# A change to a kernel

A Trainium2 kernel in raw Bass. Each change is traced through the code before it is run; then its result is given, and at the end why.

## The inputs

From the reference program:

~~~python
kernel_name = 'mk_flamingo_gated_d4_seqx_r8_f4e1b5'
~~~

The reference program's inputs, by name, type and shape:

~~~text
x: float32 [128, 64, 128]
ctx_1024: float32 [128, 64, 128]
mask_1x1xSxS2_ik0: int32 [1, 1, 64, 64]
mask_BxS2_bf0: bool [128, 64]
g_xattn: float32 [4]
g_ffn: float32 [4]
L0_ffn_in_proj_w: float32 [384, 128]
L0_ffn_in_proj_b: float32 [384]
L0_ffn_out_proj_w: float32 [128, 128]
L0_ffn_out_proj_b: float32 [128]
L0_ffn_ln1_g: float32 [128]
L0_ffn_ln1_b: float32 [128]
L0_ffn_ln2_g: float32 [128]
L0_ffn_ln2_b: float32 [128]
L0_ffn_wg: float32 [128, 8]
L0_ffn_w1: float32 [8, 128, 512]
L0_ffn_b1: float32 [8, 512]
L0_ffn_w2: float32 [8, 512, 128]
L0_ffn_b2: float32 [8, 128]
L1_xattn_w_sim: float32 [384]
L1_xattn_b_sim: float32 [1]
L1_xattn_W_qv: float32 [512, 128]
L1_xattn_b_qv: float32 [128]
L1_ffn_Wg: float32 [16, 128]
L1_ffn_W1: float32 [16, 128, 128]
L1_ffn_b1: float32 [16, 128]
L1_ffn_W2: float32 [16, 128, 128]
L1_ffn_b2: float32 [16, 128]
L1_ffn_W3: float32 [16, 128, 128]
L1_ffn_b3: float32 [16, 128]
L2_xattn_w_q: float32 [128, 128]
L2_xattn_b_q: float32 [128]
L2_xattn_w_k: float32 [128, 128]
L2_xattn_b_k: float32 [128]
L2_xattn_w_v: float32 [128, 128]
L2_xattn_b_v: float32 [128]
L2_xattn_w_o: float32 [128, 128]
L2_xattn_b_o: float32 [128]
L2_ffn_gamma: float32 [128]
L2_ffn_beta: float32 [128]
L2_ffn_router_w: float32 [8, 128]
L2_ffn_W1: float32 [8, 128, 512]
L2_ffn_W2: float32 [8, 512, 128]
L3_xattn_Wq: float32 [128, 128]
L3_xattn_bq: float32 [128]
L3_xattn_Wk: float32 [128, 128]
L3_xattn_bk: float32 [128]
L3_xattn_Wv: float32 [128, 128]
L3_xattn_bv: float32 [128]
L3_xattn_Wo: float32 [128, 128]
L3_xattn_bo: float32 [128]
L3_xattn_ln1_g: float32 [128]
L3_xattn_ln1_b: float32 [128]
L3_xattn_W1: float32 [128, 512]
L3_xattn_b1: float32 [512]
L3_xattn_W2: float32 [512, 128]
L3_xattn_b2: float32 [128]
L3_xattn_ln2_g: float32 [128]
L3_xattn_ln2_b: float32 [128]
L3_ffn_Wq: float32 [128, 128]
L3_ffn_routers: float32 [255, 128]
L3_ffn_leaf_keys: float32 [256, 128]
L3_ffn_leaf_values: float32 [256, 128]
L3_ffn_Wout_w: float32 [128, 128]
L3_ffn_Wout_b: float32 [128]
~~~

## The kernel

This version passes the check below. Parts that the changes do not touch are left out, as marked.

~~~python
from contextlib import ExitStack
import numpy as np
import concourse.bass as bass
from concourse import mybir
F32 = mybir.dt.float32
F32R = mybir.dt.float32r
U8 = mybir.dt.uint8
I32 = mybir.dt.int32
ALU = mybir.AluOpType
ACT = mybir.ActivationFunctionType
AX = mybir.AxisListType
P = 128
B, S, D = 128, 64, 128
TOKENS = B * S
TILES = TOKENS // P
G = 4
GROUPS = TILES // G
N = G * P
# ... lines 19 to 28 left out
FFN = 512
LEAVES = 256
BIG = 3.4028234e38
def reuse(eng, sem, value):
    if not (isinstance(value, int) and value <= 0):
        eng.wait_ge(sem, value)
# ... lines 35 to 37 left out
def over_groups(front, main, eng):
    front(0, 0)
    main(0, 0, lambda *parts: front(1, 1, *parts))
    main(1, 1, lambda *parts: front(2, 0, *parts))
    with eng.Fori(1, GROUPS // 2 - 1) as pair:
        main(pair * 2, 0, lambda *parts: front(pair * 2 + 1, 1, *parts))
        main(pair * 2 + 1, 1, lambda *parts: front(pair * 2 + 2, 0, *parts))
    main(GROUPS - 2, 0, lambda *parts: front(GROUPS - 1, 1, *parts))
    main(GROUPS - 1, 1, lambda *parts: None)
# ... lines 47 to 62 left out
def each_group(step, eng):
    step(0, 0)
    step(1, 1)
    with eng.Fori(1, GROUPS // 2) as pair:
        step(pair * 2, 0)
        step(pair * 2 + 1, 1)
# ... lines 69 to 76 left out
        self.bank = [ctx.enter_context(nc.psum_tensor(f"bank{k}", [P, 512], F32)) for k in range(8)]
# ... lines 78 to 88 left out
    def sem(self, what):
        self.sems.append(self.nc.alloc_semaphore(f"{self.name}_{what}"))
        return self.sems[-1]
    def sb(self, what, shape, dt=F32):
        return self.ctx.enter_context(self.nc.sbuf_tensor(f"{self.name}_{what}", shape, dt))
class LayerNorm:
# ... lines 95 to 99 left out
        self.rstd = ph.sb(f"{what}_rstd", [P, G])
# ... lines 101 to 110 left out
    def pool_rstd(self, pool, i):
        wait_apart(pool, self.var_done, i * G + G, self.chip.passed["pool"])
        pool.tensor_scalar(self.var_eps[:, :], self.mv[:, :, 1], LN_EPS, None, ALU.add).then_inc(self.eps_added, 1)
        pool.wait_ge(self.eps_added, i + 1)
        pool.tensor_tensor(self.rstd[:, :], self.var_eps[:, :], self.chip.neg_half[:, :], ALU.pow)\
            .then_inc(self.rstd_done, 1)
# ... lines 117 to 135 left out
def constants(chip):
    nc, dram = chip.nc, chip.dram
    with Phase(chip, "const") as ph:
        loaded, gates, filled = ph.sem("loaded"), ph.sem("gates"), ph.sem("filled")
# ... lines 140 to 154 left out
def l0_mix(chip):
    nc, dram, x_all, bank = chip.nc, chip.dram, chip.x_all, chip.bank
    with Phase(chip, "l0mix") as ph:
        ln = LayerNorm(ph, "ln")
# ... lines 159 to 206 left out
                def front(i, h):
                    wait_apart(v, loaded[h], loads(i, h, 2), chip.passed["v"])
                    ln.vector_stats(v, i, lambda t: tile_of(x_all, i, t))
                def main(i, h, nxt):
                    ln.vector_apply(v, i, lambda t: tile_of(x_all, i, t), xn[:, h], xn_done)
                    nxt()
                    v.wait_ge(r_done, i + 1)
                    v.wait_ge(xn_done, i * G + G)
                    v.tensor_tensor(scaled[:, :], xn[:, h].rearrange("p t d -> p (t d)"), bank[h][:, :], ALU.mult)\
                        .then_inc(scaled_done, 1)
                    reuse(v, stored[h], loads(i - 2, h))
                    v.wait_ge(scaled_done, i + 1)
                    v.scalar_tensor_tensor(out=x_out[:, h], in0=scaled[:, :].rearrange("p (t d) -> p t d", t=G),
                                           scalar=tanh_g, in1=group_of(x_all, i), op0=ALU.mult, op1=ALU.add)\
                        .then_inc(out_done, 1)
                over_groups(front, main, v)
def l0_attention(chip, y1_all, logits):
    nc, dram, x_all, bank, ident = chip.nc, chip.dram, chip.x_all, chip.bank, chip.ident
    H, HD0 = L0_HEADS, L0_HD
    scale = HD0 ** -0.5
    with Phase(chip, "l0att") as ph:
# ... lines 228 to 259 left out
            def main(i, h, nxt):
                for s in range(G):
                    slot(i, h, s)
                    if s in parts:
                        nxt(*parts[s])
            over_lagging(front, main, eng, 3)
        with nc.Block() as block:
# ... lines 267 to 276 left out
            def _(pool):
                pool.wait_ge(w_in, 9 * DMA)
                def rstd(i, h):
                    ln0.pool_rstd(pool, i)
# ... lines 281 to 296 left out
                def front(i, h, *parts):
                    rstd(0, 0)
                    rstd(1, 1)
# ... lines 300 to 311 left out
            def _(pe):
# ... lines 313 to 335 left out
                def turn(i, t):
# ... lines 337 to 369 left out
                def front(i, h, *parts):
                    for part in parts or (turn_z, make_qk, make_v):
                        part(i, h)
# ... lines 373 to 383 left out
            def _(act):
                act.wait_ge(w_in, 9 * DMA)
                act.wait_ge(consts_done, 2)
                def z_out(i, h):
                    act.wait_ge(z_turned, i + 1)
                    act.activation(z_t[:, h], bank[6][:, :], ACT.Identity).then_inc(z_t_done, 1)
# ... lines 390 to 393 left out
                def k_parts(i, h, heads):
                    act.wait_ge(k_made, i + 1)
                    reuse(act, scored, (i - 1) * G)
                    for n in heads:
                        act.activation(k_heads[:, h, :, n, :], bank[6][:, :].rearrange("p (t m) -> p t m", t=G),
                                       ACT.Identity, bias=k_bias[:, n:n + 1], scale=of_head[:, n:n + 1]).then_inc(k_out, 1)
# ... lines 400 to 403 left out
                def exp(i, t):
                    act.wait_ge(topped, i * G + t + 1)
                    reuse(act, p_turned, (i - 1) * G + t + 1)
                    for n in range(H):
                        act.activation(probs[:, t, n, :], bank[t % 2][:, n * P:(n + 1) * P], ACT.Exp,
                                       bias=neg_top[:, t, n:n + 1], accum_out=sums[:, t, n:n + 1]).then_inc(exped, 1)
# ... lines 410 to 414 left out
                def o_out(i, h):
                    act.wait_ge(o_made, i * G + G)
                    reuse(act, proj_done, i - 1)
                    act.activation(o_t[:, h], bank[4][:, :], ACT.Identity).then_inc(o_t_done, 1)
                def y1_out(i, h):
                    act.wait_ge(y1_turned, i + 1)
                    reuse(act, stored[h], loads(i - 2, h))
                    act.activation(y1_t[:, h], bank[3][:, :], ACT.Identity).then_inc(y1_t_done, 1)
# ... lines 423 to 426 left out
                def front(i, h, *parts):
                    for part in parts or (z_out, k_first, q_part, k_last):
                        part(i, h)
# ... lines 430 to 482 left out
                def front(i, h, *parts):
                    if parts:
                        value_rows(i, h)
                    else:
                        for g in range(2):
                            stats(g, g)
                            apply(g, g)
                        value_rows(i, h)
# ... lines 491 to 505 left out
    nc, dram, bank = chip.nc, chip.dram, chip.bank
    E = L0_E
# ... lines 508 to 566 left out
def l0_experts(chip, y1_all, weight):
    nc, dram, x_all, bank, ident = chip.nc, chip.dram, chip.x_all, chip.bank, chip.ident
    E, C = L0_E, L0_FF // P
    with Phase(chip, "l0moe") as ph:
        ln = LayerNorm(ph, "ln")
        w1_t, w2 = ph.sb("w1_t", [P, E, C, D]), ph.sb("w2", [P, E, C, D])
        b1, b1_wide, b2 = ph.sb("b1", [P, E, C]), ph.sb("b1_wide", [P, E * C * E + 8]), ph.sb("b2", [E, D])
# ... lines 574 to 576 left out
        w_now, w_t = ph.sb("w_now", [P, 2, G, E]), ph.sb("w_t", [E, 2, N])
        acc, normed = ph.sb("acc", [P, 2, G, D]), ph.sb("normed", [P, G, D])
# ... lines 579 to 581 left out
        w_now_done, w_turned, w_t_done, biased = (ph.sem("w_now"), ph.sem("w_turned"), ph.sem("w_t"), ph.sem("biased"))
        made, used, acc_done = ph.sem("made"), ph.sem("used"), ph.sem("acc")
# ... lines 584 to 588 left out
        with nc.Block() as block:
# ... lines 590 to 611 left out
            def _(pe):
# ... lines 613 to 623 left out
                def step(i, h):
# ... lines 625 to 629 left out
                    pe.wait_ge(w_t_done, i + 1)
# ... lines 631 to 633 left out
                    mm.then_inc(biased, 1)
# ... lines 635 to 644 left out
            def _(act):
                def step(i, h):
                    act.wait_ge(w_turned, i + 1)
                    act.activation(w_t[:, h], bank[6][0:E, :], ACT.Identity).then_inc(w_t_done, 1)
                each_group(step, act)
            @block.vector
            def _(v):
                v.wait_ge(w_in, 6 * DMA)
                v.wait_ge(b1_zero, 1)
                v.tensor_copy(b1_wide[:, 0:E * (C * E + 1)].rearrange("p (e r) -> p e r", e=E)[:, :, 0:C * E]
                              .rearrange("p e (c k) -> p e c k", c=C)[:, :, :, 0], b1[:, :, :]).then_inc(b1_spread, 1)
# ... lines 656 to 661 left out
                v.tensor_tensor(b12[:, :], bank[2][0:E, 0:D], b2[:, :], ALU.add).then_inc(merged_out, 1)
                def front(i, h):
                    v.tensor_scalar(w_now[:, h], weight[:, bass.ds(i * G, G), :], 1.0, None, ALU.mult)\
                        .then_inc(w_now_done, 1)
                def main(i, h, nxt):
                    nxt()
                    for t in range(G):
                        v.wait_ge(made, i * G + t + 1)
                        for e in range(E):
                            if e:
                                v.wait_ge(used, i * G * E + t * E + e)
# ... lines 673 to 676 left out
                            mm.then_inc(used, 1)
                    v.wait_ge(used, (i + 1) * G * E)
                    v.wait_ge(biased, i + 1)
# ... lines 680 to 692 left out
def l1_mix(chip):
    nc, dram, x_all, bank, ident = chip.nc, chip.dram, chip.x_all, chip.bank, chip.ident
    with Phase(chip, "l1mix") as ph:
        ln = LayerNorm(ph, "ln")
# ... lines 697 to 707 left out
        hq_t, ehq_t, ehc_t = ph.sb("hq_t", [P, N]), ph.sb("ehq_t", [P, N]), ph.sb("ehc_t", [P, N])
        out = ph.sb("out", [P, N])
# ... lines 710 to 721 left out
        feats_done, mixed, biased, x_done = ph.sem("feats"), ph.sem("mixed"), ph.sem("biased"), ph.sem("x")
# ... lines 723 to 726 left out
        with nc.Block() as block:
            @block.sync
            def _(sp):
# ... lines 730 to 737 left out
                each_group(step, sp)
            @block.gpsimd
            def _(pool):
                pool.memset(attn[:, :, :, :], 0.0).then_inc(zeroed, 1)
                each_group(lambda i, h: ln.pool_rstd(pool, i), pool)
            @block.tensor
            def _(pe):
                pe.wait_ge(w_in, 5 * DMA)
                def front(i, h):
                    pe.wait_ge(e_done, i * G + G)
                    reuse(pe, e_t_done, i)
                    transposes(pe, bank[0], [e[:, h, t, :] for t in range(G)], ident).then_inc(e_turned, 1)
                def main(i, h, nxt):
# ... lines 751 to 781 left out
                    nxt()
# ... lines 783 to 789 left out
                over_groups(front, main, pe)
            @block.scalar
            def _(act):
                def front(i, h):
                    act.wait_ge(e_turned, i + 1)
                    act.activation(e_t[:, h], bank[0][:, :], ACT.Identity).then_inc(e_t_done, 1)
                def main(i, h, nxt):
                    act.wait_ge(shifted, i + 1)
                    act.activation(sim[:, :, :], sim[:, :, :], ACT.Exp).then_inc(exped, 1)
                    act.wait_ge(pick_shifted, i + 1)
                    act.activation(pick[:, :, :], pick[:, :, :], ACT.Exp).then_inc(pick_exped, 1)
                    act.wait_ge(attn_turned, i + 1)
                    act.activation(attn_t[:, :], bank[3][:, :], ACT.Identity).then_inc(attn_t_done, 1)
                    act.wait_ge(hq_done, i + 1)
                    act.activation(hq_t[:, :], bank[4][:, :], ACT.Identity).then_inc(hq_out, 1)
                    nxt()
                over_groups(front, main, act)
            @block.vector
            def _(v):
                v.wait_ge(w_in, 5 * DMA)
                v.wait_ge(zeroed, 1)
                def front(i, h):
                    ln.vector_stats(v, i, lambda t: tile_of(x_all, i, t))
                    ln.vector_apply(v, i, lambda t: tile_of(x_all, i, t), e[:, h], e_done)
# ... lines 814 to 817 left out
                def main(i, h, nxt):
# ... lines 819 to 843 left out
                    nxt()
# ... lines 845 to 862 left out
                    v.tensor_tensor(tiles(out[:, :]), tiles(bank[7][:, :]),
                                    bqv[:, :].unsqueeze(1).to_broadcast([P, G, D]), ALU.add).then_inc(biased, 1)
                    v.wait_ge(biased, i + 1)
                    v.scalar_tensor_tensor(out=group_of(x_all, i), in0=tiles(out[:, :]), scalar=tanh_g,
                                           in1=group_of(x_all, i), op0=ALU.mult, op1=ALU.add).then_inc(x_done, 1)
                over_groups(front, main, v)
def l1_ffn(chip):
    nc, dram, x_all, bank, ident = chip.nc, chip.dram, chip.x_all, chip.bank, chip.ident
    E, EG, PER = L1_E, L1_GROUPS, L1_E // L1_GROUPS
    with Phase(chip, "l1ffn") as ph:
        ln = LayerNorm(ph, "ln")
        w1, w3, w2 = ph.sb("w1", [P, E, P]), ph.sb("w3", [P, E, P]), ph.sb("w2", [P, E, D])
        wg, b1, b3, b2 = ph.sb("wg", [P, E]), ph.sb("b1", [P, E]), ph.sb("b3", [P, E]), ph.sb("b2", [E, D])
        earlier = ph.sb("earlier", [P, EG, EG])
        w13_high, w13_low = (ph.sb(n, [P, 2, E, P], F32R) for n in ("w13_high", "w13_low"))
        z, z_t = ph.sb("z", [P, G, D]), ph.sb("z_t", [P, N])
        z_high, z_low = ph.sb("z_high", [P, 2, N], F32R), ph.sb("z_low", [P, 2, N], F32R)
        gate, kept = ph.sb("gate", [P, G, E]), ph.sb("kept", [P, G, E])
        gtop, above, tied = ph.sb("gtop", [P, G, EG]), ph.sb("above", [P, G * EG, EG]), ph.sb("tied", [P, G * EG, EG])
        rank, gsel = ph.sb("rank", [P, G * EG]), ph.sb("gsel", [P, G * EG])
        best8, sel, tie = ph.sb("best8", [P, G, 8]), ph.sb("sel", [P, G, E]), ph.sb("tie", [P, G, E])
        n_above, tie_no = ph.sb("n_above", [P, G]), ph.sb("tie_no", [P, G, E])
# ... lines 885 to 891 stand in the diff
        w_high_done, w_low_done = ph.sem("w_high"), ph.sem("w_low")
# ... lines 893 to 899 stand in the diff
        STEPS = sum(PARTS)
        with nc.Block() as block:
            @block.sync
            def _(sp):
                for dst, name in ((wg[:, :], "l1_wg"), (b1[:, :], "l1_b1"), (b3[:, :], "l1_b3"), (b2[:, :], "l1_b2"),
                                  (earlier[:, :, :], "earlier4"), (w1[:, :, :], "l1_w1"), (w3[:, :, :], "l1_w3"),
                                  (w2[:, :, :], "l1_w2")):
                    sp.dma_start(dst, dram[name]).then_inc(w_in, DMA)
# ... lines 908 to 914 stand in the diff
                def turn(i, h):
                    pe.wait_ge(z_done, i * G + G)
                    reuse(pe, w_t_done, i)
                    transposes(pe, bank[0], [z[:, t, :] for t in range(G)], ident).then_inc(z_turned, 1)
                def router(i, h):
                    pe.wait_ge(z_t_done, i + 1)
                    for t in range(G):
                        for b in range(2):
                            r = slice(b * S, (b + 1) * S)
                            mm = pe.matmul(bank[7][r, t * E:(t + 1) * E], z_t[:, t * P + b * S:t * P + (b + 1) * S],
                                           wg[:, :], start=True, stop=True)
                    mm.then_inc(gated, 1)
                def weights(i, h):
                    pe.wait_ge(route, (i + 1) * STEPS)
                    pe.wait_ge(z_low_done, i + 1)
                    for t in range(G):
# ... lines 931 to 938 stand in the diff
                        pe.wait_ge(z_low_done, i + 1)
                    pe.wait_ge(w_low_done, e // 4 * 2 + 2)
                    z_parts = (z_high[:, h], z_low[:, h])
# ... lines 942 to 948 stand in the diff
                    k = e % 2
# ... lines 950 to 963 stand in the diff
                                nxt(part)
                    pe.wait_ge(w_t_done, i + 1)
                    reuse(pe, used, i * (E + 1) + E - 1)
                    for t in range(G):
                        mm = pe.matmul(bank[5][:, t * D:(t + 1) * D], w_t[:, h, t * P:(t + 1) * P], b2[:, :],
                                       start=True, stop=True)
                    mm.then_inc(made_y, 1)
                over_groups(front, main, pe)
            @block.scalar
            def _(act):
                act.wait_ge(w_in, 8 * DMA)
                for e in range(0, E, 4):
                    for k, source in enumerate((w1, w3)):
                        act.activation(w13_high[:, k, e:e + 4, :], source[:, e:e + 4, :], ACT.Identity).then_inc(w_high_done, 1)
                def z_out(i, h):
                    act.wait_ge(z_turned, i + 1)
                    reuse(act, gated, i)
                    act.activation(z_t[:, :], bank[0][:, :], ACT.Identity).then_inc(z_t_done, 1)
                    act.activation(z_high[:, h], bank[0][:, :], ACT.Identity).then_inc(z_high_done, 1)
                def gates(i, h):
                    act.wait_ge(gated, i + 1)
                    act.activation(gate[:, :, :].rearrange("p t e -> p (t e)"), bank[7][:, 0:G * E], ACT.Sigmoid)\
                        .then_inc(gate_done, 1)
                def weights_out(i, h):
# ... lines 988 to 1004 stand in the diff
                v.wait_ge(w_in, 8 * DMA)
                v.wait_ge(ones_set, 1)
                for e in range(0, E, 4):
# ... lines 1008 to 1011 left out
                def norm(i, h):
                    ln.vector_stats(v, i, lambda t: tile_of(x_all, i, t))
                    ln.vector_apply(v, i, lambda t: tile_of(x_all, i, t), z, z_done)
                def z_rest(i, h):
                    v.wait_ge(z_high_done, i + 1)
                    reuse(v, made3, (i - 1) * E)
                    v.tensor_tensor(z_low[:, h], bank[0][:, :], z_high[:, h].bitcast(F32), ALU.subtract)\
                        .then_inc(z_low_done, 1)
                at = steps = 0
# ... lines 1021 to 1024 left out
                def settled():
                    v.wait_ge(route, at + steps)
                def choose_groups(i, h):
                    nonlocal at, steps
                    at, steps = i * STEPS, 0
# ... lines 1030 to 1050 left out
                def choose_experts(i, h):
                    nonlocal at, steps
                    at, steps = i * STEPS, PARTS[0]
# ... lines 1054 to 1062 left out
                    wait_apart(v, route, at + steps, chip.passed["v"])
# ... lines 1064 to 1077 left out
                def weigh(i, h):
                    nonlocal at, steps
                    at, steps = i * STEPS, PARTS[0] + PARTS[1]
# ... lines 1081 to 1095 left out
                    step(v.scalar_tensor_tensor(out=w[:, h], in0=sel[:, :, :], scalar=ROUTE_SCALE,
                                                in1=wsum[:, :].unsqueeze(2).to_broadcast([P, G, E]),
                                                op0=ALU.mult, op1=ALU.mult))
                    assert steps == STEPS
# ... lines 1100 to 1111 stand in the diff
                    for t in range(G):
                        y = bank[5 + e % 2][:, t * D:(t + 1) * D]
                        if e:
                            mm = v.scalar_tensor_tensor(out=acc[:, t, :], in0=y, scalar=w[:, h, t, e:e + 1],
                                                        in1=acc[:, t, :], op0=ALU.mult, op1=ALU.add)
                        else:
# ... lines 1118 to 1127 stand in the diff
                                nxt(part)
                    v.wait_ge(made_y, (i + 1) * (E + 1))
                    v.wait_ge(used, i * (E + 1) + E)
                    v.tensor_tensor(acc[:, :, :].rearrange("p t d -> p (t d)"), acc[:, :, :]
                                    .rearrange("p t d -> p (t d)"), bank[5][:, :], ALU.add).then_inc(used, 1)
                    v.wait_ge(used, (i + 1) * (E + 1))
                    v.scalar_tensor_tensor(out=group_of(x_all, i), in0=acc[:, :, :], scalar=tanh_g,
                                           in1=group_of(x_all, i), op0=ALU.mult, op1=ALU.add).then_inc(x_done, 1)
                over_groups(front, main, v)
UNITS = 2 * G
def over_slots(front, slot, parts, eng):
    def main(i, h, nxt):
        for s in range(UNITS):
            slot(i, h, s)
            if s in parts:
                nxt(*parts[s])
# ... lines 1144 to 1146 left out
def cross_attention(chip, name, gate, masked_scores, after):
    nc, dram, x_all, bank, ident = chip.nc, chip.dram, chip.x_all, chip.bank, chip.ident
# ... lines 1149 to 1153 left out
    with Phase(chip, name) as ph:
        ln = LayerNorm(ph, "ln")
# ... lines 1156 to 1158 left out
        ctx_t = ph.sb("ctx_t", [P, 2, N])
        z, z_t = ph.sb("z", [P, 2, G, D]), ph.sb("z_t", [P, N])
# ... lines 1161 to 1163 left out
        rsum, o, o_t = ph.sb("rsum", [P, 2, 2 * HP, 2]), ph.sb("o", [P, G, D]), ph.sb("o_t", [P, N])
# ... lines 1165 to 1181 left out
        with nc.Block() as block:
            @block.sync
            def _(sp):
# ... lines 1185 to 1194 left out
                each_group(step, sp)
            @block.gpsimd
            def _(pool):
# ... lines 1198 to 1202 left out
                def rstd(i, h):
                    ln.pool_rstd(pool, i)
# ... lines 1205 to 1209 left out
                def front(i, h, *parts):
                    for part in parts or (rstd,):
                        part(i, h)
                def slot(i, h, s):
                    unit_ago(i, s, 0, shift)
                    if s == 6:
                        ago(i, 1, lambda g: tail.pool_rstd(pool, g))
# ... lines 1217 to 1219 left out
                over_slots(front, slot, {1: (rstd,)}, pool)
            @block.tensor
            def _(pe):
                pe.wait_ge(w_in, 9 * DMA)
                def halves_of(dst, w, src, done):
                    moving = src.rearrange("p (t b s) -> p t b s", t=G, b=2)
                    for b in range(2):
                        for f in range(F):
                            mm = pe.matmul(dst[half_rows(b), f * N // 2:(f + 1) * N // 2],
# ... lines 1229 to 1258 left out
                def turn(i, u):
# ... lines 1260 to 1279 left out
                def front(i, h, *parts):
                    for part in parts or (make_k, turn_z, make_q, make_v):
                        part(i, h)
# ... lines 1283 to 1291 left out
                def slot(i, h, s):
                    unit_ago(i, s, 0, lambda g, u: scores(g, h, u))
                    unit_ago(i, s, TURN, turn)
# ... lines 1295 to 1301 left out
            def _(act):
# ... lines 1303 to 1305 left out
                def z_out(i, h):
                    act.wait_ge(z_turned, i + 1)
                    act.activation(z_t[:, :], bank[6][:, :], ACT.Identity).then_inc(z_t_done, 1)
                def q_parts(i, h):
                    act.wait_ge(q_made, i + 1)
                    reuse(act, scored, (i - 1) * U)
                    for b in range(2):
                        for f in range(F):
                            r = half_rows(b)
                            act.activation(q_blocks[r, h, f, :, b * S:(b + 1) * S],
                                           bank[6][r, f * N // 2:(f + 1) * N // 2].rearrange("p (t s) -> p t s", t=G),
                                           ACT.Identity, bias=q_bias[r, f:f + 1], scale=scale).then_inc(q_out, 1)
# ... lines 1318 to 1331 left out
                def turned(i, u):
                    act.wait_ge(p_turned, i * U + u + 1)
                    reuse(act, pv_done, i * U + u - 1)
                    act.activation(probs_t[:, u % 2].rearrange("p a q -> p (a q)"), bank[2 + u % 2][:, :],
                                   ACT.Identity).then_inc(p_t_done, 1)
                def front(i, h, *parts):
                    for part in parts or (*k_at, z_out, q_parts):
                        part(i, h)
                def o_out(i):
                    act.wait_ge(o_turned, i + 1)
                    act.activation(o_t[:, :], bank[5][:, :], ACT.Identity).then_inc(o_t_done, 1)
# ... lines 1343 to 1382 left out
                def front(i, h, *parts):
                    for part in parts or (stats, apply, value_rows, table):
                        part(i, h)
# ... lines 1386 to 1455 left out
class AddToX:
    def __init__(self, ph, chip, bias):
        self.chip, self.bias, self.x_done = chip, bias, ph.sem("x")
# ... lines 1459 to 1466 left out
    def pool_rstd(self, pool, i):
        pass
# ... lines 1469 to 1474 left out
    def vector(self, v, i, out, tanh_g):
        x = self.chip.x_all
        v.scalar_tensor_tensor(out=group_of(x, i), in0=out[:, :, :], scalar=tanh_g, in1=group_of(x, i),
                               op0=ALU.mult, op1=ALU.add).then_inc(self.x_done, 1)
def l2_ffn(chip):
    nc, dram, x_all, bank, ident = chip.nc, chip.dram, chip.x_all, chip.bank, chip.ident
    E, C = L2_E, L2_H // P
    with Phase(chip, "l2ffn") as ph:
        ln, ln2 = LayerNorm(ph, "ln"), LayerNorm(ph, "ln2")
        w1, w2 = ph.sb("w1", [P, E, L2_H]), ph.sb("w2", [P, E, C, D])
# ... lines 1485 to 1493 left out
        hid, acc = ph.sb("hid", [P, 2, C, N]), ph.sb("acc", [P, G, D])
# ... lines 1495 to 1500 left out
        made_h, hid_done, made_y, used, x_done = (ph.sem("made_h"), ph.sem("hid"), ph.sem("made_y"), ph.sem("used"),
                                                  ph.sem("x"))
        tanh_g = chip.tanh_g[:, 6:7]
        PARTS = (2, 5 + 2 * G, 5)
        STEPS = sum(PARTS)
        row = lambda ap: ap[:, :].unsqueeze(1).to_broadcast([P, G, D])
        with nc.Block() as block:
# ... lines 1508 to 1520 left out
            def _(pe):
                pe.wait_ge(w_in, 5 * DMA)
                def turn(i, h):
# ... lines 1524 to 1526 left out
                def router(i, h):
# ... lines 1528 to 1535 left out
                def front(i, h, *parts):
                    for part in parts or (turn, router):
                        part(i, h)
                def hidden(i, h, e):
                    if e == 0:
                        pe.wait_ge(z_low_done, i + 1)
                    pe.wait_ge(w1_low_done, e + 1)
                    for c in range(C):
                        use = (i * E + e) * C + c
                        col = slice(c * P, (c + 1) * P)
                        reuse(pe, hid_done, use - 3)
                        split_product(pe, bank[1 + c][:, :], (w1_high[:, e, col], w1_low[:, e, col]),
                                      (z_high[:, h], z_low[:, h])).then_inc(made_h, 1)
                def outputs(i, h, e):
                    pe.wait_ge(hid_done, (i * E + e + 1) * C)
# ... lines 1551 to 1556 left out
                    mm.then_inc(made_y, 1)
                def main(i, h, nxt):
                    hidden(i, h, 0)
                    for e in range(E):
                        if e + 1 < E:
                            hidden(i, h, e + 1)
                        outputs(i, h, e)
                        for at, part in ((3, turn), (4, router)):
                            if e == at:
                                nxt(part)
                over_groups(front, main, pe)
            @block.scalar
            def _(act):
                act.wait_ge(w_in, 5 * DMA)
                for e in range(E):
                    act.activation(w1_high[:, e], w1[:, e], ACT.Identity).then_inc(w1_high_done, 1)
                def z_out(i, h):
                    act.wait_ge(z_turned, i + 1)
                    reuse(act, gated, i)
                    act.activation(z_t[:, :], bank[0][:, :], ACT.Identity).then_inc(z_t_done, 1)
                    act.activation(z_high[:, h], bank[0][:, :], ACT.Identity).then_inc(z_high_done, 1)
# ... lines 1578 to 1580 left out
                def front(i, h, *parts):
                    for part in parts or (z_out, exps):
                        part(i, h)
                def main(i, h, nxt):
                    for e in range(E):
                        for c in range(C):
                            act.wait_ge(made_h, (i * E + e) * C + c + 1)
                            if c == 0:
                                reuse(act, made_y, i * E + e - 1)
                            act.activation(hid[:, e % 2, c], bank[1 + c][:, :], ACT.Silu).then_inc(hid_done, 1)
                        for at, part in ((4, z_out), (5, exps)):
                            if e == at:
                                nxt(part)
                over_groups(front, main, act)
            @block.vector
            def _(v):
# ... lines 1597 to 1602 left out
                at = steps = 0
# ... lines 1604 to 1607 left out
                def settled():
                    v.wait_ge(route, at + steps)
# ... lines 1610 to 1625 left out
                def shift(i, h):
                    nonlocal at, steps
                    at, steps = i * STEPS, 0
# ... lines 1629 to 1634 left out
                def choose(i, h):
                    nonlocal at, steps
                    at, steps = i * STEPS, PARTS[0]
# ... lines 1638 to 1651 left out
                def weigh(i, h):
                    nonlocal at, steps
                    at, steps = i * STEPS, PARTS[0] + PARTS[1]
# ... lines 1655 to 1667 left out
                def front(i, h, *parts):
                    for part in parts or (norm, norm_again, z_rest, shift, choose, weigh):
                        part(i, h)
                def main(i, h, nxt):
                    for e in range(E):
                        v.wait_ge(made_y, i * E + e + 1)
# ... lines 1674 to 1676 left out
                        else:
                            v.wait_ge(used, i * E + e)
# ... lines 1679 to 1682 left out
                        mm.then_inc(used, 1)
# ... lines 1684 to 1686 left out
                    v.wait_ge(used, (i + 1) * E)
                    v.scalar_tensor_tensor(out=group_of(x_all, i), in0=acc[:, :, :], scalar=tanh_g,
                                           in1=group_of(x_all, i), op0=ALU.mult, op1=ALU.add).then_inc(x_done, 1)
                over_groups(front, main, v)
class NormToY:
    def __init__(self, ph, chip, out_bias, y_all):
        self.chip, self.out_bias, self.y_all = chip, out_bias, y_all
        self.ln = LayerNorm(ph, "ln1")
        self.gain, self.bias = ph.sb("ln1_g", [P, D]), ph.sb("ln1_b", [P, D])
# ... lines 1696 to 1698 left out
    def load(self, sp):
        sp.dma_start(self.gain[:, :], self.chip.dram["l3_ln1_g"]).then_inc(self.gain_in, DMA)
        sp.dma_start(self.bias[:, :], self.chip.dram["l3_ln1_b"]).then_inc(self.gain_in, DMA)
# ... lines 1702 to 1710 left out
    def pool_rstd(self, pool, i):
        self.ln.pool_rstd(pool, i)
# ... lines 1713 to 1727 left out
def l3_mlp(chip, y_all):
    nc, dram, x_all, bank, ident = chip.nc, chip.dram, chip.x_all, chip.bank, chip.ident
    C = FFN // P
    with Phase(chip, "l3mlp") as ph:
        ln = LayerNorm(ph, "ln")
        w1, w2, b1 = ph.sb("w1", [P, FFN]), ph.sb("w2", [P, C, D]), ph.sb("b1", [P, C])
        b2, ln_g, ln_b = ph.sb("b2", [P, D]), ph.sb("ln_g", [P, D]), ph.sb("ln_b", [P, D])
        y, y_t, hid = ph.sb("y", [P, 2, G, D]), ph.sb("y_t", [P, 2, N]), ph.sb("hid", [P, C, N])
# ... lines 1736 to 1738 left out
        made_h, hid_done, made_o, res_done = ph.sem("made_h"), ph.sem("hid"), ph.sem("made_o"), ph.sem("res")
        normed_done, gained, moved, x_done = ph.sem("normed"), ph.sem("gained"), ph.sem("moved"), ph.sem("x")
        tanh_g = chip.tanh_g[:, 3:4]
        row = lambda ap: ap[:, :].unsqueeze(1).to_broadcast([P, G, D])
        with nc.Block() as block:
# ... lines 1744 to 1750 left out
                def front(i, h):
                    reuse(pool, res_done, (i - 1) * 2)
                    pool.tensor_copy(y[:, h], group_of(y_all, i)).then_inc(y_done, 1)
                def main(i, h, nxt):
                    nxt()
                    ln.pool_rstd(pool, i)
                over_groups(front, main, pool)
            @block.tensor
            def _(pe):
                pe.wait_ge(w_in, 6 * DMA)
                def front(i, h):
                    pe.wait_ge(y_done, i + 1)
                    transposes(pe, bank[h], [y[:, h, t, :] for t in range(G)], ident).then_inc(y_turned, 1)
                def main(i, h, nxt):
                    pe.wait_ge(y_t_done, i + 1)
                    for c in range(C):
                        reuse(pe, hid_done, i * C + c - 3)
                        pe.matmul(bank[2 + c][:, :], w1[:, c * P:(c + 1) * P], y_t[:, h], start=True, stop=True)\
                            .then_inc(made_h, 1)
                    nxt()
                    pe.wait_ge(hid_done, i * C + C)
                    reuse(pe, res_done, (i - 1) * 2)
                    for t in range(G):
                        for c in range(C):
                            mm = pe.matmul(bank[6 + h][:, t * D:(t + 1) * D], hid[:, c, t * P:(t + 1) * P],
                                           w2[:, c, :], start=(c == 0), stop=(c == C - 1))
                    mm.then_inc(made_o, 1)
                over_groups(front, main, pe)
            @block.scalar
            def _(act):
                act.wait_ge(w_in, 6 * DMA)
                def front(i, h):
                    act.wait_ge(y_turned, i + 1)
                    act.activation(y_t[:, h], bank[h][:, :], ACT.Identity).then_inc(y_t_done, 1)
                def main(i, h, nxt):
                    reuse(act, made_o, i)
                    for c in range(C):
                        act.wait_ge(made_h, i * C + c + 1)
                        act.activation(hid[:, c], bank[2 + c][:, :], ACT.Gelu, bias=b1[:, c:c + 1])\
                            .then_inc(hid_done, 1)
                    nxt()
                over_groups(front, main, act)
            @block.vector
            def _(v):
# ... lines 1795 to 1798 left out
                def step(i, h):
# ... lines 1800 to 1812 left out
                    v.tensor_tensor(group_of(x_all, i), normed[:, :, :], group_of(x_all, i), ALU.add)\
                        .then_inc(x_done, 1)
                each_group(step, v)
def l3_tree(chip):
    nc, dram, x_all, bank, ident = chip.nc, chip.dram, chip.x_all, chip.bank, chip.ident
    NODES, C = LEAVES - 1, LEAVES // P
    with Phase(chip, "l3tree") as ph:
        ln = LayerNorm(ph, "ln")
# ... lines 1821 to 1828 left out
        lp_turned, lp_t_done, summed, biased, x_done = (ph.sem("lp_turned"), ph.sem("lp_t"), ph.sem("summed"),
                                                        ph.sem("biased"), ph.sem("x"))
# ... lines 1831 to 1834 left out
        STEPS = 2 * DEPTH
# ... lines 1836 to 1858 left out
                def front(i, h):
                    pe.wait_ge(z_done, i * G + G)
                    transposes(pe, bank[0], [z[:, t, :] for t in range(G)], ident).then_inc(z_turned, 1)
                    pe.wait_ge(z_t_done, i + 1)
                    reuse(pe, gate_done, i * 2)
                    for t in range(G):
                        c = (t % 2) * LEAVES
                        mm = pe.matmul(bank[1 + t // 2][:, c:c + NODES], z_t[:, h, t * P:(t + 1) * P],
                                       wr[:, 0:NODES], start=True, stop=True)
                        if t % 2:
                            mm.then_inc(gated, 1)
# ... lines 1870 to 1886 left out
                def front(i, h):
                    act.wait_ge(z_turned, i + 1)
                    act.activation(z_t[:, h], bank[0][:, :], ACT.Identity).then_inc(z_t_done, 1)
                    for b in range(2):
                        act.wait_ge(gated, i * 2 + b + 1)
                        act.activation(gate[:, h, 2 * b:2 * b + 2, 0:NODES],
                                       bank[1 + b][:, :].rearrange("p (t m) -> p t m", t=2)[:, :, 0:NODES],
                                       ACT.Sigmoid).then_inc(gate_done, 1)
                def main(i, h, nxt):
                    for c in range(C):
                        act.wait_ge(lp_turned, i * C + c + 1)
                        act.activation(lp_t[:, c], bank[3 + c][:, :], ACT.Identity).then_inc(lp_t_done, 1)
                    nxt()
# ... lines 1900 to 1905 left out
                def front(i, h):
                    ln.vector_stats(v, i, lambda t: tile_of(x_all, i, t))
                    ln.vector_apply(v, i, lambda t: tile_of(x_all, i, t), z, z_done)
# ... lines 1909 to 2066 left out
~~~

## The check

Each version is built for the chip and then run in the instruction-level simulator with its race detector on. The run must end, and the outputs must be finite and agree with the reference within bounds. A version can fail by a data race, a semaphore race, a deadlock, NaN or inf, wrong values, a read of memory that it has not written, or a refusal by the build. The simulator fills memory that was never written with NaN and refuses most reads of bytes that still belong to an earlier tile.

## Change 1, to the kernel above

~~~diff
--- before.py
+++ after.py
@@ -885,7 +885,8 @@
         ones = ph.sb("ones", [P, E])
         wsum, w = ph.sb("wsum", [P, G]), ph.sb("w", [P, 2, G, E])
         w_t = ph.sb("w_t", [E, 2, N])
-        act1, hid = ph.sb("act1", [P, 2, N]), ph.sb("hid", [P, 2, N])
+        K = 4
+        act1, act3, hid = ph.sb("act1", [P, K, N]), ph.sb("act3", [P, K, N]), ph.sb("hid", [P, K, N])
         acc = ph.sb("acc", [P, G, D])
         w_in, ones_set = ph.sem("w_in"), ph.sem("ones_set")
         z_done, z_turned, z_t_done = ph.sem("z"), ph.sem("z_turned"), ph.sem("z_t")
@@ -893,7 +894,8 @@
         z_high_done, z_low_done = ph.sem("z_high"), ph.sem("z_low")
         gated, gate_done, route = ph.sem("gated"), ph.sem("gate"), ph.sem("route_steps")
         w_turned, w_t_done = ph.sem("w_turned"), ph.sem("w_t")
-        made1, made3, act1_done, hid_done = ph.sem("made1"), ph.sem("made3"), ph.sem("act1"), ph.sem("hid")
+        made1, made3 = ph.sem("made1"), ph.sem("made3")
+        act1_done, act3_done, hid_done = ph.sem("act1"), ph.sem("act3"), ph.sem("hid")
         made_y, used, x_done = ph.sem("made_y"), ph.sem("used"), ph.sem("x")
         tanh_g = chip.tanh_g[:, 5:6]
         PARTS = (5 + 2 * G, 6 + 2 * G, 7)
@@ -908,7 +910,25 @@
             @block.gpsimd
             def _(pool):
                 pool.memset(ones[:, :], 1.0).then_inc(ones_set, 1)
-                each_group(lambda i, h: ln.pool_rstd(pool, i), pool)
+                def gate_hidden(i, experts):
+                    for e in experts:
+                        pool.wait_ge(act3_done, i * E + e + 1)
+                        reuse(pool, made_y, i * (E + 1) + e - K + 1)
+                        pool.tensor_tensor(hid[:, e % K], act1[:, e % K], act3[:, e % K], ALU.mult)\
+                            .then_inc(hid_done, 1)
+                def rstd(i, h):
+                    ln.pool_rstd(pool, i)
+                def lead(i, h):
+                    gate_hidden(i, range(2))
+                def front(i, h, *parts):
+                    for part in parts or (rstd, lead):
+                        part(i, h)
+                def main(i, h, nxt):
+                    gate_hidden(i, range(2, 4))
+                    nxt(rstd)
+                    gate_hidden(i, range(4, E))
+                    nxt(lead)
+                over_groups(front, main, pool)
             @block.tensor
             def _(pe):
                 pe.wait_ge(w_in, 8 * DMA)
@@ -931,8 +951,12 @@
                         mm = pe.transpose(bank[0][0:E, t * P:(t + 1) * P], w[:, h, t, :], ident[:, :])
                     mm.then_inc(w_turned, 1)
                 def front(i, h, *parts):
-                    for part in parts or (turn, router, weights):
+                    for part in parts or (turn, router, weights, lead0, lead1):
                         part(i, h)
+                def lead0(i, h):
+                    hidden(i, h, 0)
+                def lead1(i, h):
+                    hidden(i, h, 1)
                 def hidden(i, h, e):
                     k = e % 2
                     if e == 0:
@@ -942,7 +966,7 @@
                     reuse(pe, act1_done, i * E + e - 1)
                     split_product(pe, bank[1 + k][:, :], (w13_high[:, 0, e, :], w13_low[:, 0, e, :]), z_parts)\
                         .then_inc(made1, 1)
-                    reuse(pe, hid_done, i * E + e - 1)
+                    reuse(pe, act3_done, i * E + e - 1)
                     split_product(pe, bank[3 + k][:, :], (w13_high[:, 1, e, :], w13_low[:, 1, e, :]), z_parts)\
                         .then_inc(made3, 1)
                 def outputs(i, h, e):
@@ -950,14 +974,15 @@
                     pe.wait_ge(hid_done, i * E + e + 1)
                     reuse(pe, used, i * (E + 1) + e - 1)
                     for t in range(G):
-                        mm = pe.matmul(bank[5 + k][:, t * D:(t + 1) * D], hid[:, k, t * P:(t + 1) * P], w2[:, e, :],
+                        mm = pe.matmul(bank[5 + k][:, t * D:(t + 1) * D], hid[:, e % K, t * P:(t + 1) * P], w2[:, e, :],
                                        start=True, stop=True)
                     mm.then_inc(made_y, 1)
                 def main(i, h, nxt):
-                    hidden(i, h, 0)
                     for e in range(E):
-                        if e + 1 < E:
-                            hidden(i, h, e + 1)
+                        if e + 2 < E:
+                            hidden(i, h, e + 2)
+                        else:
+                            nxt(lead1 if e + 1 == E else lead0)
                         outputs(i, h, e)
                         for at, part in ((5, turn), (7, router), (E - 1, weights)):
                             if e == at:
@@ -988,17 +1013,26 @@
                     act.wait_ge(w_turned, i + 1)
                     act.activation(w_t[:, h], bank[0][0:E, :], ACT.Identity).then_inc(w_t_done, 1)
                 def front(i, h, *parts):
-                    for part in parts or (z_out, gates, weights_out):
+                    for part in parts or (z_out, gates, weights_out, lead):
                         part(i, h)
+                def drain(i, e):
+                    act.wait_ge(made1, i * E + e + 1)
+                    reuse(act, hid_done, i * E + e - K + 1)
+                    act.activation(act1[:, e % K], bank[1 + e % 2][:, :], ACT.Silu, bias=b1[:, e:e + 1])\
+                        .then_inc(act1_done, 1)
+                    act.wait_ge(made3, i * E + e + 1)
+                    act.activation(act3[:, e % K], bank[3 + e % 2][:, :], ACT.Identity, bias=b3[:, e:e + 1])\
+                        .then_inc(act3_done, 1)
+                def lead(i, h):
+                    drain(i, 0)
+                    drain(i, 1)
                 def main(i, h, nxt):
-                    for e in range(E):
-                        act.wait_ge(made1, i * E + e + 1)
-                        reuse(act, hid_done, i * E + e - 1)
-                        act.activation(act1[:, e % 2], bank[1 + e % 2][:, :], ACT.Silu, bias=b1[:, e:e + 1])\
-                            .then_inc(act1_done, 1)
-                        for at, part in ((6, z_out), (8, gates), (E - 1, weights_out)):
+                    for e in range(2, E):
+                        drain(i, e)
+                        for at, part in ((7, z_out), (9, gates)):
                             if e == at:
                                 nxt(part)
+                    nxt(lead, weights_out)
                 over_groups(front, main, act)
             @block.vector
             def _(v):
@@ -1100,12 +1134,6 @@
                 def front(i, h, *parts):
                     for part in parts or (norm, z_rest, choose_groups, choose_experts, weigh):
                         part(i, h)
-                def gate_hidden(i, h, e):
-                    k = e % 2
-                    v.wait_ge(made3, i * E + e + 1)
-                    v.wait_ge(act1_done, i * E + e + 1)
-                    v.scalar_tensor_tensor(out=hid[:, k], in0=bank[3 + k][:, :], scalar=b3[:, e:e + 1],
-                                           in1=act1[:, k], op0=ALU.add, op1=ALU.mult).then_inc(hid_done, 1)
                 def add_output(i, h, e):
                     v.wait_ge(made_y, i * (E + 1) + e + 1)
                     reuse(v, used, i * (E + 1) + e)
@@ -1118,10 +1146,7 @@
                             mm = v.tensor_scalar(acc[:, t, :], y, w[:, h, t, e:e + 1], None, ALU.mult)
                     mm.then_inc(used, 1)
                 def main(i, h, nxt):
-                    gate_hidden(i, h, 0)
                     for e in range(E):
-                        if e + 1 < E:
-                            gate_hidden(i, h, e + 1)
                         add_output(i, h, e)
                         for at_e, part in ((2, norm), (7, z_rest), (8, choose_groups), (10, choose_experts), (12, weigh)):
                             if e == at_e:
~~~

### Trace

1. The diff, in order.
 - Buffers: `act1`, new `act3` and `hid` get `K = 4` slots of N = 512 fp32. New semaphore `act3_done`.
 - Pool: new `gate_hidden` forms `hid[:, e % K]` from `act1` and `act3`; `lead` does experts 0 and 1 of the next group; `over_groups` replaces `each_group`.
 - PE: `lead0` and `lead1` join `front`. Banks 3 and 4 now wait on `act3_done`; `outputs` reads `hid[:, e % K]`; `main` runs `hidden` two experts ahead.
 - ACT: `drain` empties banks 1/2 into `act1` and 3/4 into `act3`; `z_out` and `gates` move to 7 and 9; `nxt(lead, weights_out)` closes the group.
 - Vector: `gate_hidden` is removed, with its waits on `made3` and `act1_done` and its increment of `hid_done`.

2. Legality and space. Pool's `tensor_tensor` takes three SBUF operands, so the Trainium skill's rule that GpSimd cannot touch PSUM is kept. ACT may read PSUM, and `b3[:, e:e + 1]` is a [P,1] bias loaded before `w_in` reaches 8 * DMA. Growth is 2 + 2 slots plus 4 slots of 2 KiB, or 16 KiB per partition. The three weight tensors and the two split ones take about 56 KiB if E is 16, so no tight total appears. `lead` and `drain` are defined before `over_groups` calls them.

3. Does each PSUM bank from 1 to 4 stay whole? `hidden(i, h, e)` waits for `act1_done` and `act3_done` at `i * E + e - 1`. For i = 0, e = 2 that is 1, the drain of expert 0, the last user of banks 1 and 3. For i = 1, e = 0 it is E - 1, the drain of expert E - 2, with the same parity when E is even. These banks are covered.

4. Do the four SBUF slots hold? `drain(i, e)` waits `hid_done >= i * E + e - 3`; at e = 4 that is 1, so Pool has read slot 0. `gate_hidden` waits `act3_done >= i * E + e + 1` only. It also reads `act1`, written just before on ACT; the Trainium skill states ScalarE's queue is strict FIFO, and Vector's `mm.then_inc(used, 1)` on only the last of G instructions relies on in-order completion in the same way. For `hid`, `made_y >= i * (E + 1) + e - 3` at i = 0, e = 4 is 1, `outputs` 0. At i = 1, e = 0 it is E - 2, meaning experts up to E - 3 are output, one past the needed E - 4. The slots are safe with E a multiple of 4; its value is in a left-out line.

5. Can the new order lock up? First group: PE runs `turn`, `router`, `weights`, `lead0`, `lead1`; ACT runs `z_out`, `gates`, `weights_out`, `lead`; Pool runs `rstd`, then `lead`. Each wait points at work already passed. Middle: Pool runs experts 2 and 3, then `rstd(i + 1)`, which needs Vector's `norm` after `add_output` 2; that needs `outputs` 2, whose `hid` Pool has made. PE's `turn` follows `outputs` 5, after `hidden` 7, so ACT's `z_out` after `drain` 7 is served. The router follows `outputs` 7, after `hidden` 9, so `gates` after `drain` 9 is served too. End: `lead0` precedes `outputs` E - 2 and waits only for drains up to E - 2 and `z_low_done`, given by `z_rest` at 7. ACT's `lead` then precedes `weights_out`, and PE's `lead1` precedes `weights`. No cycle appears.

6. What ordering left with the removed Vector block? `z_rest` still waits for `made3 >= (i - 1) * E`, and its z slots alternate, so that pair holds. The remaining user of `hid_done` is `outputs`, which writes banks 5 and 6. Before the change `hid_done` came from Vector: the increment for expert 0 of group i followed all of Vector's `main(i - 1)`. PE's `pe.wait_ge(hid_done, i * E + e + 1)` therefore also meant that Vector had finished the previous group.

7. Is that needed? Bank 5 carries even experts and also the bias product. The last reader of group i - 1 is
`.rearrange("p t d -> p (t d)"), bank[5][:, :], ALU.add).then_inc(used, 1)`
which brings `used` from i * (E + 1) - 1 to i * (E + 1). The next writer is `outputs(i, h, 0)` into `bank[5 + 0]`, guarded by `reuse(pe, used, i * (E + 1) + e - 1)`. At i = 1, e = 0 the value is E. `used` reaches E after `add_output` of expert E - 1, before the bias add. The explicit wait is one short, and only the old Vector `hid_done` covered it.

8. Does another path cover it now? PE after the bias matmuls (`made_y` = E + 1) goes to `main(1)`: `hidden(1, h, 2)` waits for drain 0 of group 1 on ACT, which depends on PE's `lead0` and on Pool's `hid_done`. `outputs(1, h, 0)` waits for `hid_done >= E + 1` from Pool, which needs `act3_done >= E + 1` and `made_y >= E - 2`. None of these waits for Vector's bias add. `weights(1)` waits for `route`, produced by `weigh` at expert 12, earlier in Vector's order. Pool's `rstd` needs only the norm near expert 2. So nothing orders the two.

9. Is the next expert also exposed? `outputs(1, h, 1)` writes bank 6 and waits for `used >= E + 1`, which includes the bias add. The hole is expert 0 of every group from 1 on. There Vector reads all of bank 5 in [P, 512] while PE may overwrite it, same bank and quadrants. The Trainium skill names a TensorE write beside a VectorE read of one bank and quadrant as a collision. `hidden(1, h, 2)` lies between on PE and may spend time, but time is not an order.

10. Forecast: the buffers, operands and progress look sound. The one fault is the missing order between Vector's bias add and PE's first output of the next group on bank 5. It is unordered on every schedule, so a race detector is expected to report it before values could be compared.

Verdict before the run: it fails with a data race (chance of passing: 8 in 100).

### Result

The version failed with a data race.

~~~text
PsumBankConflict: PSUM bank conflict (core 0): DVE READ(bank5) and the earlier PE WRITE(bank5) both use PSUM bank 5, partitions 0-31, and nothing orders them: the earlier instruction is PE instruction #2283 and engine DVE is only synchronized with PE instructions through #2273.
Prior Instruction I-5997 :  PE Matmult out=[dt.float32@bank5_set+384:[[512, 128], [1, 128]]] in=[dt.float32@l1ffn_w2_set:[[2048, 128], [1, 128]], dt.float32@l1ffn_hid_set+384:[[2048, 128], [1, 128]]] start_tensor_calc=True stop_tensor_calc=True tile_size=(128, 128) tile_position=(0, 0)  update:S[l1ffn_made_y]++1
Current Instruction I-8348 : DVE TensorTensor wait:S[l1ffn_used]>=16 out=[dt.float32@l1ffn_acc_set:[[512, 128], [1, 512]]] in=[dt.float32@l1ffn_acc_set:[[512, 128], [1, 512]], dt.float32@bank5_set:[[512, 128], [1, 512]]] op=AluOpType.add  update:S[l1ffn_used]++1
~~~

## Trying a fix

Step 7 found this fault. The second `bank5` operand and `used` >= 16 identify group 0's bias add, with E = 16; I-5997, reading `w2` and `hid` slot 0, is `outputs(1, h, 0)`. Its guard asks for 16; the repair must ask for 17.

~~~diff
--- before.py
+++ after.py
@@ -973,5 +973,5 @@
                     k = e % 2
                     pe.wait_ge(hid_done, i * E + e + 1)
-                    reuse(pe, used, i * (E + 1) + e - 1)
+                    reuse(pe, used, i * (E + 1) + max(e - 1, 0))
                     for t in range(G):
                         mm = pe.matmul(bank[5 + k][:, t * D:(t + 1) * D], hid[:, e % K, t * P:(t + 1) * P], w2[:, e, :],
~~~

For expert 0 the guard becomes `i * (E + 1)`, which the previous group's bias add supplies; every other expert keeps its count, and group 0 still skips the wait. Vector reaches that add from `made_y` alone, with the bias matmuls already issued, so no cycle appears. With E = 16 the four-slot reuse counts and the parity of the banks also hold. What remains is a second fault in left-out lines, hidden by the first stop. Chance of passing: 90 in 100.

The patched version failed with a data race.

~~~text
RaceCondition: Single-core race (core 0)
WRITE(l1ffn_acc) without proper synchronization with prior op READ(l1ffn_acc) which is DVE instruction #2276, but this WRITE is only synchronized with DVE instructions through #2275.
Prior Instruction I-8346 : DVE TensorScalarPtr wait:S[l1ffn_used]>=17 out=[dt.float32@x_all_set:[[8192, 128], [1, 512]]] in=[dt.float32@l1ffn_acc_set:[[512, 128], [1, 512]], dt.float32@tanh_g_set+5:[[8, 128], [1, 1]], dt.float32@x_all_set:[[8192, 128], [1, 512]]] op0=AluOpType.mult reverse0=False op1=AluOpType.add reverse1=False apply_transpose=False is_tensor_scalar_addr=False is_scalar_tensor_tensor=True is_tensor_tensor_scan=False negate_second_output=False  update:S[l1ffn_x]++1
[cut]
~~~

### A second try, on top of the first

The bank 5 fault is gone, and one that it hid now shows. I-8346, the group-ending `scalar_tensor_tensor` into `x_all`, reads `acc` as DVE #2276; its `used` >= 17 places it at the end of group 0. The message is cut before the writer, very likely the next group's `add_output(1, h, 0)`, which waits `used` >= 17 and so knows DVE only through #2275, the bias add. The read increments `x_done`, which no printed Vector line waits for. Before change 1, Vector's `gate_hidden` followed that read, and its `hid_done` came back through PE's `outputs` and `made_y`. Moving it to Pool cut that loop. A repair must order the first write of `acc` after the previous read: expert 0 waits for `x_done` at `i`, one increment per finished group.

~~~diff
--- before.py
+++ after.py
@@ -1138,4 +1138,6 @@
                     v.wait_ge(made_y, i * (E + 1) + e + 1)
                     reuse(v, used, i * (E + 1) + e)
+                    if e == 0:
+                        reuse(v, x_done, i)
                     for t in range(G):
                         y = bank[5 + e % 2][:, t * D:(t + 1) * D]
~~~

Group `i` starts only after `i` increments of `x_done`, each from an instruction already issued on Vector, so the wait cannot lock up; group 0 skips it. Later experts inherit the order through `used`. The other links that Vector's old `hid_done` gave are replaced by `route`, `z_low_done` and `made_y` as far as the printed lines show. The risk is another same-engine reuse in the left-out routing or norm lines. Chance of passing: 88 in 100.

The patched version passed the check.

The pass confirms both waits together, not on a chip; the second was never run alone. The patch puts PE's expert 0 after Vector's bias add, and Vector's next `acc` write after the read. The writer of `acc` stays inferred, since its message is cut; the pass agrees with the inference. The run shows that the detector asks for the second wait, not that a chip needs it. "What remains is a second fault in left-out lines" is false: the wait that cured it went into the printed `add_output`. "From `made_y` alone" is false: the bias add also waits on `used`.

## Why change 1 failed

The rule for bank 5 is the message's "nothing orders them": the last reader must be ordered before the overwrite, by the count of the writer's own wait or by another chain of waits. Vector's own `gate_hidden`, issued after its wait for the bias add, had supplied that order.

The rule for `acc` is the second message's "without proper synchronization": the detector does not take Vector's program order as ordering a write after its own earlier read.

On a chip an overlap on bank 5 would do harm: the Trainium skill's PSUM page says the hardware does not arbitrate, raises `PSUM_COLLISION` and corrupts reads. Whether the two overlap in time is not run.

The trace in hindsight. Steps 7 and 8 decided the first fault, and the first message bears them out. Step 10 is false in "The one fault": losing Vector's `hid_done` also left `acc` unguarded between groups, a same-engine order that step 6 did not list.

Step 6 is false in "The remaining user of `hid_done` is `outputs`": ACT's `drain` also waits on it, with `reuse(act, hid_done, i * E + e - K + 1)`, as step 4 had used. Step 5 is false in "waits only for drains up to E - 2 and `z_low_done`": `w_low_done` is awaited as well. Neither alters the finding on bank 5.

In step 4 the "only" after `act3_done` holds for what `gate_hidden` reads: it also waits on `made_y`, as that step goes on to say. Step 4 left the multiple of 4 open; E = 16 settles it. Its slot counts and step 5's freedom from deadlock held in the passing run of the patched version.

To carry over. When the producer of a semaphore moves to another engine, list what its increments implied about the old engine's earlier work, for other engines and for the old engine itself, and recount each wait that relied on it, especially at the first trip of the next group.
